# A change to a kernel

A Trainium2 kernel in raw Bass. Each change is traced through the code before it is run; then its result is given, and at the end why.

## The inputs

From the reference program:

~~~python
kernel_name = 'mk_gnn_preln_d4_gnn_r8_3bf275'
~~~

The reference program's inputs, by name, type and shape:

~~~text
x: float32 [6250, 64]
src: int32 [200000]
dst: int32 [200000]
edge_type_8: int32 [200000]
edge_weight: float32 [200000]
L0_gnn_w1: float32 [64, 64]
L0_gnn_b1: float32 [64]
L0_gnn_w2: float32 [64, 64]
L0_gnn_b2: float32 [64]
L1_gnn_W1: float32 [128, 64]
L1_gnn_b1: float32 [64]
L1_gnn_W2: float32 [64, 64]
L1_gnn_b2: float32 [64]
L2_gnn_W_self: float32 [64, 64]
L2_gnn_b_self: float32 [64]
L2_gnn_W_neigh: float32 [64, 64]
L2_gnn_b_neigh: float32 [64]
L3_gnn_basis1: float32 [4, 64, 64]
L3_gnn_comp1: float32 [8, 4]
L3_gnn_root1: float32 [64, 64]
L3_gnn_bias1: float32 [64]
L3_gnn_basis2: float32 [4, 64, 64]
L3_gnn_comp2: float32 [8, 4]
L3_gnn_root2: float32 [64, 64]
L3_gnn_bias2: float32 [64]
~~~

## The kernel

This version passes the check below. Parts that the changes do not touch are left out, as marked.

~~~python
import concourse.bass as bass
from concourse import mybir
from contextlib import ExitStack
N = 6250
E = 200000
D = 64
T = 8
NB = 4
P = 128
J = 50
NPAD = P * J
ST = 2
GH = 2
G = ST * GH
SH = P * GH
SC = ST * SH
K = 8
KD = 4
NI = -(-E // (SC * K))
NS = NI * K
EP = NS * SC
EH = EP // ST
NCH = NS * G
# ... lines 24 to 26 left out
HB = 16
HQ = 2
# ... lines 29 to 46 left out
MIDROW = (EH - SH * 2) * ST + (P - 1) * 2 * G + G + GH - 1
def gnn_kernel(nc, x, src, dst, typ, wgt, dst_row, prev_row, typ_row,
# ... lines 49 to 63 left out
    group_d = nc.dram_tensor("node_group_rows", [NS, P], f16).ap()
    sums_d = nc.dram_tensor("slot_sums", [NPAD + SLOTS, AW], f32).ap()
    with ExitStack() as ctx:
# ... lines 67 to 70 left out
        src_i = sb("src_i", [P, NCH + K * G], i32)
        srct_i = sb("srct_i", [P, NCH + K * G], i32)
# ... lines 73 to 105 left out
        grp = sb("node_groups", [P, NS])
        nodes = sb("nodes_in_groups", [P, NS])
        grp_id = sb("group_ids", [P, JA, P], f16)
        node_id = sb("node_ids", [P, JB])
        grows = sb("group_rows", [P, K, P], f16)
        picked = sb("picked_nodes", [P, D, JB])
        ident = sb("ident", [P, P])
# ... lines 113 to 119 left out
        pair = sb("pair", [P, ST])
# ... lines 121 to 130 left out
        idx = sb("idx", [P, K, G], i32)
        gat = sb("gat", [P, K, GH, ST, D])
        flags = sb("flags", [P, 2, KD, SH], bf16)
        keep = flags[:, 0, :, :]
        typb = flags[:, 1, :, :]
        keep8 = flags[:, :, :, :].rearrange("p r k n -> p (r k) n")
        dmp = sb("dmp", [P, KD, ST, GH, D])
        scn = sb("scn", [P, 2, SH])
        group_t = scn[:, :, :].rearrange("p b n -> p (b n)")[0:NS // 4, 0:2 * P].bitcast(f16)
        row_h = sb("row_half", [P, J])
        row_u = sb("row_edge", [P, J])
        row_q = sb("row_pair", [P, J])
        row_k = sb("row_superchunk", [P, J])
        cross = sb("cross", [P, J])
        mid = sb("mid", [P, D])
        share = sb("share", [P, JG, D])
        crow = [sb(f"crow{n}", [P, P]) for n in range(2)]
        oh = sb("oh", [P, 2, HB // HQ, P, HQ], f16)
        ol = sb("ol", [P, 2, HB // HQ, CW, HQ], f16)
        fst = sb("first_targets", [CP, CK])
        fst_k = sb("first_steps", [CP, CK])
        fst_g = sb("first_groups", [CP, HB])
        fst_u = sb("first_places", [CP, HB])
        chunk_n = sb("chunk_numbers", [CP, CK])
        step_n = sb("step_numbers", [P, NGRP])
        place_n = sb("place_in_window", [P, 1])
        mk, nx, sc_c, sc_w, sc_t = (sb(f"steps_{n}", [P, NGRP]) for n in ("marked", "next", "chunk", "window", "trash"))
        chunk_i = sb("chunk_index", [P, NGRP], i32)
        slot_i = sb("slot_index", [P, NGRP, 2], i32)
        keep_t = sb("keep_transposed", [NGRP, P], bf16)
        klm = sb("masked_sources", [P, CH])
        keys = sb("step_keys", [P, 3, P], f16)
        slr = sb("slot_rows", [P, 2, AW])
        slt = sb("slot_scans", [AW, 2, P])
        chk = gat[:, 0:2, :, :, :].rearrange("p k g t d -> p (k g t d)")
        cst = gat[:, :, :, :, :].rearrange("p (b x) g t d -> p b (x g t d)", b=2)
        srw = dmp[:, 0:2, :, :, :].rearrange("p k t g d -> p k (t g d)")[:, :, 0:AW]
        cuts = [KD * G * AW] + [2 * G * D] * 2 + [2 * SH] * 5
        shared = sb("shared", [P, max(sum(cuts), 2 * 5 * T * D)])
        at = [sum(cuts[:n]) for n in range(len(cuts))]
        axe = shared[:, 0:cuts[0]].rearrange("p (k t g d) -> p k t g d", k=KD, t=ST, g=GH)
        axf, axl = (shared[:, a:a + c].rearrange("p (b g t d) -> p b g t d", b=2, g=GH, t=ST)
                    for a, c in zip(at[1:3], cuts[1:3]))
        fil, fit, tpr, hsm, zed = (shared[:, a:a + c].rearrange("p (b n) -> p b n", b=2)
                              for a, c in zip(at[3:], cuts[3:]))
        ysl = shared[:, 0:2 * 5 * T * D].rearrange("p (b j n) -> p b j n", b=2, j=5)
        wprod = shared[:, 0:T * NB * D].rearrange("p (t b o) -> p t b o", t=T, b=NB)
        row_t = shared[:, 0:NCH]
        keep_r = shared[:, NCH:NCH + NCH // 2].bitcast(bf16)
# ... lines 180 to 186 stand in the diff
            return ps[:, 1024 * n:1024 * n + JG * D]
        s_edge = sem("edges_loaded")
        s_x = sem("x_loaded")
        s_row = sem("rows_loaded")
        s_w = sem("weights_loaded")
        s_const = sem("constants_made")
        s_zs = sem("zero_tiles_made")
        s_zero = sem("spread_table_zeroed")
        s_rowd = sem("flag_rows_written")
        s_flag = sem("flag_rows_made")
        s_v = sem("vector_chain")
        s_oh = sem("source_onehots_made")
        s_hist = sem("source_batches_counted")
        s_fst = sem("first_targets_loaded")
        s_split = sem("sources_split")
        s_fld = sem("edge_fields_made")
        s_foh = sem("first_onehots_made")
        s_fmk = sem("first_steps_marked")
        s_mkc = sem("marks_copied")
        s_stp = sem("steps_summed")
        s_val = sem("slot_rows_chosen")
        s_sel = sem("slot_rows_spread")
        s_tbl = sem("step_tables_made")
        s_kpt = sem("step_keeps_made")
        s_kpd = sem("step_keeps_written")
        s_kpl = sem("step_keeps_loaded")
        s_ctt = sem("chunk_fields_transposed")
        s_cte = sem("chunk_fields_kept")
        s_ctd = [sem(f"chunk_table_written{b}") for b in range(2)]
        s_x3 = sem("features_split")
        s_chk = sem("chunk_rows_gathered")
        s_klm = sem("sources_masked")
        s_kt = sem("step_keys_transposed")
        s_key = sem("step_keys_kept")
        s_soh = sem("step_onehots_made")
        s_stb = sem("step_banks_multiplied")
        s_acc = sem("step_banks_kept")
        s_blk = sem("blocks_multiplied")
        s_sum = sem("block_terms_summed")
# ... lines 226 to 251 left out
        s_gat = [sem(f"rows_gathered{k}") for k in range(K)]
        s_scl = sem("rows_scaled")
        s_turn = sem("rows_transposed")
        s_scan = sem("superchunks_scanned")
        s_back = sem("scans_transposed_back")
        s_evac = sem("scan_rows_evacuated")
        s_dump = [sem(f"scan_rows_dumped{h}") for h in range(KD // 2)]
        s_keep = [sem(f"keep_loaded{h}") for h in range(KD // 2)]
        s_axe = [sem(f"spread_rows_loaded{h}") for h in range(KD // 2)]
# ... lines 261 to 286 left out
        s_go_pe = sem("products_begun")
        s_fin = sem("result_ready")
        s_out = sem("result_written")
        MLP = 1
        PADDED = [s for s in range(NS - K, NS) if EH + s * SH >= E]
# ... lines 292 to 294 left out
        IDXF = NS + K
        def nth(q):
            return q - 1
# ... lines 298 to 330 left out
        def since(eng, semaphore, value):
            if not isinstance(value, int) or value > 0:
                eng.wait_ge(semaphore, value)
        def steps(eng, count, per, body, lag=0, tail=0):
# ... lines 335 to 337 left out
            with eng.Fori(PEEL, count - tail) as i:
                for k in range(per):
                    body(i * per + k, i, k, lambda n: True)
            for i in range(count - tail, count):
                for k in range(per):
                    body(per * i + k, i, k, lambda n: True)
            for k in range(lag):
                body(per * count + k, count, k, lambda n, k=k: n > k)
        def eights(eng, body, lag=0, tail=0):
            def unit(c, n, live):
                body(c * K + n, c, n, live)
            for n in range(K):
                unit(0, n, lambda m, n=n: n >= m)
            with eng.Fori(1, NI - tail) as c:
                for n in range(K):
                    unit(c, n, lambda m: True)
            for c in range(NI - tail, NI):
                for n in range(K):
                    unit(c, n, lambda m: True)
            for n in range(lag):
                unit(NI, n, lambda m, n=n: m > n)
        def lagged(c, n, lag):
            return (c if n >= lag else c - 1), (n - lag) % K
        def flags_loaded(q, h, i):
            return 32 * (nth(q) * NI + (NI if q > MLP else 0) + i)
# ... lines 363 to 374 left out
        def by_dma(q, n):
            return G - (n in BY_PRODUCT[q]), (GH - (n in BY_PRODUCT[q])) * (NS - K + n in PADDED)
        def gathered(q, s, c, n):
            done = sum(NI * by_dma(o, n)[0] - by_dma(o, n)[1] for o in range(1, q))
            per, left_out = by_dma(q, n)
            return 16 * (done + (c + 1) * per - left_out * is_at(s, NS - K + n))
# ... lines 381 to 383 left out
        def place(s, c, n, ahead):
            c1, n1 = c + (n + ahead) // K, (n + ahead) % K
            return s + ahead, c1, n1, not isinstance(s, int) or s + ahead < NS
        def product_bank(q, n):
            return bank(7 if q == MLP else 6 + n % 2, JB * D)
        def picked_until(q, c, n):
            if q == MLP:
                return products_until(q, c, n)
            return products_until(q, c, n - 1) if n else products_until(q, c, 0) - (K - 1 in BY_PRODUCT[q])
# ... lines 393 to 400 left out
        def _(sp):
# ... lines 402 to 427 left out
            for h in range(ST):
# ... lines 429 to 433 left out
            for t in range(ST):
                for a in range(4):
                    n = 4 * t + a
                    sp.wait_ge(s_cte, 2 * n + 2)
                    rows = ctab[(t * NS + a * (NS // 4)) * 2:(t * NS + (a + 1) * (NS // 4)) * 2, :]
                    sp.dma_start(rows.rearrange("(s u) n -> s (u n)", u=2), cst[0:NS // 4, n % 2, :]).then_inc(s_ctd[n % 2], 16)
# ... lines 440 to 457 left out
            def load_flags(s, h, n_rows, w):
                slots = keep8[:, KD * h:KD * h + KD, :] if n_rows == 1 else flags[:, :, 2 * h:2 * h + 2, :]
                for n in range(ST):
                    row = flags_d[0:n_rows, bass.ds(n * EH + s * SH, w * SH)][None, :, :].to_broadcast([D, n_rows, w * SH])
# ... lines 462 to 465 left out
                    sp.dma_start(to, row).then_inc(s_keep[h], 16)
# ... lines 467 to 470 left out
            def load_groups(c, h):
                rows = group_d[bass.ds(c * K + h * KD, KD), :].rearrange("k e -> (k e)")[None, :].to_broadcast([P, KD * P])
                sp.dma_start(grows[:, KD * h:KD * h + KD, :].rearrange("p k e -> p (k e)"), rows).then_inc(s_grl[h], 16)
            def edge_pass(q):
                if BY_PRODUCT[q]:
                    sp.wait_ge(s_grd, 16)
                    since(sp, s_msk, products_until(q, 0, 0))
# ... lines 478 to 481 left out
                for h in range(2):
# ... lines 483 to 485 left out
                    else:
                        load_flags(KD * h, h, 1, KD)
                def within(s):
                    return not isinstance(s, int) or s < NS
                def step(s, c, n, live):
                    if q != MLP and n % KD == 0 and live(KD) and within(s + KD):
                        sp.wait_ge(s_scan, nth(q) * NS + s)
                        load_flags(s + KD, 1 - n // KD, 1, KD)
                    if q == MLP and n % 2 == 0 and within(s + KD):
                        sp.wait_ge(s_axc, s + 2)
                        load_spread(s + KD, n // 2 % 2)
                    if q == MLP and n % 2 and within(s - 1 + KD):
                        sp.wait_ge(s_scan, nth(q) * NS + s + 1)
                        load_flags(s - 1 + KD, n // 2 % 2, 2, 2)
                    if BY_PRODUCT[q] and n % KD == KD - 1 and (not isinstance(c, int) or c + 1 < NI):
                        since(sp, s_msk, products_until(q, c, n + 1))
                        load_groups(c + 1, n // KD)
                eights(sp, step, 0, 1)
# ... lines 504 to 518 left out
            for h in range(KD // 2):
                sp.wait_ge(s_keep[h], flags_loaded(NPASS, h, 0))
            sp.wait_ge(s_out, 16 * NG)
        @block.gpsimd
        def _(pool):
# ... lines 524 to 535 left out
            nc.gpsimd.memset(ident[:, :], 0.0)
            nc.gpsimd.memset(lower[:, :], 0.0).then_inc(s_const, 1)
            pool.wait_ge(s_const, 1)
            nc.gpsimd.affine_select(out=ident[:, :], in_=ident[:, :], compare_op=ALU.not_equal, fill=1.0,
# ... lines 540 to 551 left out
            for n in range(ST):
# ... lines 553 to 595 left out
            for b in range(2):
                pool.wait_ge(s_ctd[b], 16 * 2 * ST)
# ... lines 598 to 606 left out
            def edge_pass(q):
# ... lines 608 to 613 left out
                def step(s, c, k, live):
                    pool.wait_ge(s_idx, nth(q) * IDXF + s + 1)
                    since(pool, s_turn, nth(q) * NS + s - (K - 1))
                    pool.sem_inc(s_go_pool, 1)
                    for g in range(G):
                        if any(is_at(s, unit) for unit in PADDED) and g % ST == ST - 1:
                            continue
                        if k in BY_PRODUCT[q] and g == G - 1:
                            continue
                        nc.gpsimd.indirect_dma_start(gat[:, k, g // ST, g % ST, :], None, table[:, :],
                                                     bass.IndirectOffsetOnAxis(ap=idx[:, k, g:g + 1], axis=0)
                                                     ).then_inc(s_gat[k], 16)
                eights(pool, step, tail=1)
                for h in range(KD // 2):
# ... lines 628 to 643 left out
        def _(act):
# ... lines 645 to 651 left out
            roots = [0]
            def root(c=slice(0, J)):
                roots[0] += 1
                act.wait_ge(s_sq, roots[0])
                nc.scalar.activation(st[1][:, c], st[0][:, c], ACT.Sqrt).then_inc(s_rt, 1)
            def keep_transposed(name, g):
                c = ORDER_T.index((name, g))
                act.wait_ge(s_lt, c + 1)
                since(act, s_lm, features_used(c))
                nc.scalar.copy(tsl[:, c % 2, :], wide(c % 2)).then_inc(s_lc, 1)
            def typed(m, g, some=range(JG)):
                for j in range(g * JG + some[0], g * JG + some[-1] + 1):
                    act.wait_ge(s_ym, m * J + j + 1)
                    y = j // 5
                    since(act, s_yd[y % 2], 16 * (m * NG + y // 2))
                    nc.scalar.copy(ysl[:, y % 2, j % 5, :], bank(4 + j % 2)).then_inc(s_ya, 1)
            def group(g):
                return slice(g * JG, g * JG + JG)
            def edge_pass(q):
                lag = 3 if q == MLP else 1
                def step(s, c, n, live):
                    b, k = n % 2, n % KD
                    if q == MLP and live(0):
                        act.wait_ge(s_axe[k // 2], 16 * (c * 2 + n // KD + 1))
                        since(act, s_turn, nth(q) * NS + s - 1)
                        for to, first in ((axf, 0), (axl, T)):
                            last = nc.scalar.copy(to[:, b, :, :, :].rearrange("p g t d -> p t g d"),
                                                  axe[:, k, :, :, first:first + D])
                        last.then_inc(s_axc, 1)
                    if q == MLP and live(2):
                        act.wait_ge(s_mlp, s - 1)
                        act.wait_ge(s_wsum, s - 1)
                        since(act, s_scan, nth(q) * NS + s - 3)
                        nc.scalar.activation(zed[:, b, :], bank(6, SH), ACT.Relu,
                                             bias=eb2[:, 0:1]).then_inc(s_zed, 1)
                        nc.scalar.copy(inv_s[:, bass.ds((s - 2) * G, G)], bank(6)[:, SH:SH + G]).then_inc(s_wev, 1)
                    if q == MLP and live(1):
                        act.wait_ge(s_hsum, s)
                        nc.scalar.activation(hsm[:, 1 - b, :], hsm[:, 1 - b, :], ACT.Relu).then_inc(s_relu, 1)
# ... lines 691 to 700 stand in the diff
                            act.dma_start(scans[bass.ds((s - lag - 1) * SC, 2 * SC), :].rearrange("(p r) d -> p (r d)", p=P),
                                          dmp[:, k1 - 1:k1 + 1, :, :, :].rearrange("p k t g d -> p (k t g d)")
                                          ).then_inc(s_dump[k1 // 2], 16)
                eights(act, step, lag)
            root()
            for n in range(4 * ST):
                for g in range(GH):
                    m = GH * n + g
                    act.wait_ge(s_ctt, m + 1)
                    since(act, s_ctd[n % 2], 16 * (n // 2))
                    nc.scalar.copy(cst[0:NS // 4, n % 2, :].rearrange("s (u f g e) -> s u f g e", u=2, f=NF, g=GH)[:, :, :, g, :],
                                   bank(4 + m % 4)[0:NS // 4, :].rearrange("s (f u e) -> s u f e", u=2, f=NF)
                                   ).then_inc(s_cte, 1)
            act.wait_ge(s_grt, 1)
            nc.scalar.copy(group_t, bank(1)[0:NS // 4, :]).then_inc(s_grk, 1)
            root()
            act.wait_ge(s_rowd, 32)
            def keep_keys(g, h, live):
                act.wait_ge(s_kt, g + 1)
                if live:
                    act.wait_ge(s_soh, 8 * g + 4 * h - 4)
                nc.scalar.copy(keys[:, :, h * BS:h * BS + BS],
                               bank(6, 3 * P).rearrange("p (f u) -> p f u", f=3)[:, :, h * BS:h * BS + BS]).then_inc(s_key, 1)
            def keep_slot_rows(b, h, live):
                act.wait_ge(s_bbk, b + 1)
                if live is not None:
                    act.wait_ge(s_slot[h], 16 * live)
                nc.scalar.copy(srw[:, h, :], bank(7, AW)).then_inc(s_srw, 1)
            keep_keys(0, 0, False)
            def group_of_steps(g, live, more):
                for n in range(8):
                    h = n // 4
                    for r in range(4):
                        act.wait_ge(s_stb, 32 * g + 4 * n + r + 1)
                        if n % 4 == 0 and r == 0 and live(1):
                            act.wait_ge(s_blk, 2 * g + h - 1)
                        i0 = n % 4 * HB + 4 * r
                        nc.scalar.copy(acc[h].rearrange("p j (s i) -> p j s i", s=WN)[:, :, :, i0:i0 + 4],
                                       bank(r, 4 * CW).rearrange("p (u j s) -> p j s u", u=4, s=WN)).then_inc(s_acc, 1)
# ... lines 740 to 792 left out
        def _(dve):
            v = nc.vector
            chained, roots = [0], [0]
            def link(ins):
                chained[0] += 1
                ins.then_inc(s_v, 1)
                dve.wait_ge(s_v, chained[0])
# ... lines 800 to 846 left out
            last_chunks = fa.rearrange("p (s g) -> p s g", g=G)[:, :, G - 1]
# ... lines 848 to 861 left out
            def step_onehots(ahead):
# ... lines 863 to 870 left out
                onehots(oh[0:CP, b, :, :, :], iota_hi[0:CP, :, :], fst_u[:, :])
# ... lines 872 to 909 left out
            def count_sources(s, i, k, live):
                b = k % 2
                since(dve, s_hist, s - 1)
                onehots(oh[:, b, :, :, :], iota_hi[:, :, :], hi_s[:, bass.ds(s * HB, HB)])
# ... lines 914 to 926 left out
            dve.wait_ge(s_ctt, GH * 4 * ST)
# ... lines 928 to 933 left out
            def fill_index(q):
                v.tensor_copy(idx[:, :, :].rearrange("p k g -> p (k g)"), idx_tab[q][:, 0:K * G]).then_inc(s_idx, K)
# ... lines 936 to 938 left out
            for n in range(ST):
# ... lines 940 to 954 left out
            def mask_sources(g):
                dve.wait_ge(s_chk, 16 * (g + 1))
                since(dve, s_kt, g)
# ... lines 958 to 979 left out
            def group_of_steps(g, live, more):
                for n in range(8):
# ... lines 982 to 986 left out
                    for to, ids, f in ((oh[:, b, :, :, :], iota_hi[:, :, :], 0),
# ... lines 988 to 1001 left out
            dense(dve, group_of_steps, last_blocks)
            def split_table(q):
                rows = ws if q == MLP else hs
                since(dve, s_tab, 16 * NG * min(q, 2))
                def by_group(a):
                    return a[:, :, :].rearrange("p (a b) d -> p a d b", b=JB)
                for n in range(3):
                    last = v.tensor_copy(x3p[:, n, :, :, :], by_group(rows))
                    if n < 2:
                        link(last)
                        link(v.tensor_tensor(by_group(hs), by_group(rows), x3p[:, n, :, :, :], ALU.subtract))
                        rows = hs
                last.then_inc(s_x3p, 1)
            def mask_groups(q, s, c, n):
                if n not in BY_PRODUCT[q]:
                    return
                h = n // KD
                dve.wait_ge(s_grl[h], 16 * (product_loads(q) + c + 1))
                since(dve, s_pgt, products_until(q, c, n - 1) if n else products_until(q, c, 0) - (K - 1 in BY_PRODUCT[q]))
                v.tensor_tensor(masks[:, n % 2, :, :], grows[:, n, :].unsqueeze(1).to_broadcast([P, JA, P]),
                                grp_id[:, :, :], ALU.is_equal).then_inc(s_msk, 1)
            def pick_nodes(q, s, c, n):
                if n not in BY_PRODUCT[q]:
                    return
                dve.wait_ge(s_pgt, products_until(q, c, n + 1))
                since(dve, s_turn, nth(q) * NS + s - (K - 1))
                since(dve, s_pick, products_until(q, c, n))
                v.scalar_tensor_tensor(out=picked[:, :, :], in0=node_id[:, :].unsqueeze(1).to_broadcast([P, D, JB]),
                                       scalar=nodes[:, bass.ds(s, 1)],
                                       in1=product_bank(q, n).rearrange("p (d b) -> p d b", b=JB),
                                       op0=ALU.is_equal, op1=ALU.mult).then_inc(s_chosen, 1)
                dve.wait_ge(s_chosen, products_until(q, c, n + 1))
                v.tensor_reduce(out=gat[:, n, GH - 1, ST - 1, :], in_=picked[:, :, :], axis=AX.X,
                                op=ALU.add).then_inc(s_pick, 1)
            def edge_pass(q):
                scale = wgt_tab[q]
                if BY_PRODUCT[q]:
                    split_table(q)
                    for s in range(3):
# ... lines 1041 to 1047 stand in the diff
                    link(v.tensor_copy(fit[:, 1, SH - 1:SH], ps[:, 512 * 6 + 1:512 * 6 + 2]))
                def step(s, c, n, live):
                    b = n % 2
                    if live(0):
                        dve.wait_ge(s_gat[n], gathered(q, s, c, n))
                        v.tensor_copy(idx[:, n, :], idx_tab[q][:, bass.ds((s + K) * G, G)]).then_inc(s_idx, 1)
                        if n in BY_PRODUCT[q] and scale is not None:
                            dve.wait_ge(s_pick, products_until(q, c, n + 1))
                        if scale is not None:
                            rows4 = gat[:, n, :, :, :].rearrange("p g t d -> p (g t) d")
                            v.tensor_tensor(rows4, rows4,
                                            scale[:, bass.ds(s * G, G)].unsqueeze(2).to_broadcast([P, G, D]),
                                            ALU.mult).then_inc(s_scl, 1)
                    if q == MLP and live(0):
                        s1, c1, n1, there = place(s, c, n, 1)
                        if there:
                            pick_nodes(q, s1, c1, n1)
                        dve.wait_ge(s_turn, nth(q) * NS + s + 1)
                        dve.wait_ge(s_keep[n // 2 % 2], flags_loaded(q, n // 2 % 2, c * 2 + n // KD + 1))
                        since(dve, s_fil, s)
                        v.tensor_tensor_scan(fil[:, b, :], keep[:, n % KD, :], bank(4 + b, SH),
                                             fil[:, 1 - b, SH - 1:SH], ALU.mult, ALU.add)
                        v.tensor_tensor_scan(fit[:, b, :], keep[:, n % KD, :], bank(4 + b)[:, SH:2 * SH],
                                             fit[:, 1 - b, SH - 1:SH], ALU.mult, ALU.add).then_inc(s_fil, 1)
                        dve.wait_ge(s_fil, s + 1)
                        since(dve, s_mlp, s - 1)
                        v.tensor_tensor(hsm[:, b, :], bank(b, SH), fil[:, b, :], ALU.add).then_inc(s_hsum, 1)
                        since(dve, s_wsum, s - 1)
# ... lines 1076 to 1082 stand in the diff
                            values, kept, op = zed[:, 1 - b, :], keep[:, n1 % KD, :], ALU.max
                        else:
                            dve.wait_ge(s_turn, nth(q) * NS + s)
                            dve.wait_ge(s_keep[n1 // KD], flags_loaded(q, n1 // KD, c1 + 1))
                            values, kept, op = bank(1 - b, SH), keep8[:, n1, :], ALU.add
                        since(dve, s_scan, nth(q) * NS + s - 1)
                        since(dve, s_back, nth(q) * NS + s - 2)
                        v.tensor_tensor_scan(scn[:, 1 - b, :], kept, values,
                                             scn[:, b, SH - 1:SH], ALU.mult, op).then_inc(s_scan, 1)
                    if live(0):
                        for ahead, work in ((1, pick_nodes), (3, mask_groups)):
# ... lines 1094 to 1100 stand in the diff
            v.tensor_tensor_scan(csum[:, :], ones[:, :], deg[:, :], 0.0, ALU.mult, ALU.add).then_inc(s_tot, 1)
            link(v.tensor_scalar(dmask[:, :], deg[:, :], 1.0, None, ALU.min))
            dve.wait_ge(s_pre, 1)
            link(v.tensor_copy(pre[:, :], bank(6, 1)))
            link(v.tensor_scalar(csum[:, :], csum[:, :], pre[:, 0:1], None, ALU.add))
            def whole(result, scale, step):
                link(v.tensor_scalar(result, result, scale, -(step - 1) / (2.0 * step), ALU.mult, ALU.add))
                link(v.tensor_scalar(result, result, ROUND, None, ALU.add))
                link(v.tensor_scalar(result, result, ROUND, None, ALU.subtract))
            def row_of(result, e):
                link(v.tensor_scalar(row_h[:, :], e, float(EH), None, ALU.is_ge))
                link(v.scalar_tensor_tensor(out=row_u[:, :], in0=row_h[:, :], scalar=-float(EH), in1=e,
                                            op0=ALU.mult, op1=ALU.add))
                link(v.tensor_copy(row_q[:, :], row_u[:, :]))
                whole(row_q[:, :], 1.0 / (2 * SH), 2 * SH)
                link(v.scalar_tensor_tensor(out=row_u[:, :], in0=row_q[:, :], scalar=-2.0 * SH, in1=row_u[:, :],
                                            op0=ALU.mult, op1=ALU.add))
                link(v.tensor_scalar(row_k[:, :], row_u[:, :], float(SH), None, ALU.is_ge))
                link(v.scalar_tensor_tensor(out=row_u[:, :], in0=row_k[:, :], scalar=-float(SH), in1=row_u[:, :],
                                            op0=ALU.mult, op1=ALU.add))
                link(v.scalar_tensor_tensor(out=row_h[:, :], in0=row_h[:, :], scalar=float(GH), in1=row_u[:, :],
                                            op0=ALU.mult, op1=ALU.add))
                link(v.scalar_tensor_tensor(out=row_h[:, :], in0=row_k[:, :], scalar=float(G), in1=row_h[:, :],
                                            op0=ALU.mult, op1=ALU.add))
                link(v.scalar_tensor_tensor(out=row_h[:, :], in0=row_q[:, :], scalar=2.0 * SC, in1=row_h[:, :],
                                            op0=ALU.mult, op1=ALU.add))
                whole(row_u[:, :], 1.0 / GH, GH)
                return v.scalar_tensor_tensor(out=result, in0=row_u[:, :], scalar=float(2 * G - GH), in1=row_h[:, :],
                                              op0=ALU.mult, op1=ALU.add)
            link(v.tensor_scalar(st[2][:, :], csum[:, :], -1.0, 0.0, ALU.add, ALU.max))
            row_of(end_i[:, :], st[2][:, :]).then_inc(s_endi, 1)
            link(v.tensor_tensor(st[2][:, :], csum[:, :], deg[:, :], ALU.subtract))
            link(row_of(st[2][:, :], st[2][:, :]))
            link(v.tensor_tensor(st[2][:, :], st[2][:, :], nid[:, :], ALU.subtract))
            link(v.tensor_tensor(st[2][:, :], st[2][:, :], dmask[:, :], ALU.mult))
            link(v.tensor_tensor(start_i[:, :], st[2][:, :], nid[:, :], ALU.add))
            link(v.tensor_tensor(cross[:, :], csum[:, :], deg[:, :], ALU.subtract))
            link(v.tensor_scalar(cross[:, :], cross[:, :], float(EH), None, ALU.is_lt))
            link(v.scalar_tensor_tensor(out=cross[:, :], in0=csum[:, :], scalar=float(EH), in1=cross[:, :],
# ... lines 1140 to 1148 left out
            for t in range(NG + 2):
# ... lines 1150 to 1161 left out
                if 0 <= t - 2 < NG:
# ... lines 1163 to 1165 left out
                    dve.sem_inc(s_sprd, 1)
                    dve.sem_inc(s_tabrdy, 1)
# ... lines 1168 to 1186 left out
            dve.sem_inc(s_lin, NG)
# ... lines 1188 to 1205 left out
            dve.sem_inc(s_lin, NG)
# ... lines 1207 to 1216 left out
            dve.sem_inc(s_lin, NG)
# ... lines 1218 to 1226 left out
        def _(pe):
            pe.wait_ge(s_const, 2)
            for ahead in range(2):
                pe.wait_ge(s_foh, ahead + 1)
                for c in range(CK):
                    last = nc.tensor.matmul(bank(1)[:, ahead * P:ahead * P + NGRP], oh[0:CP, ahead, c // HQ, :, c % HQ],
# ... lines 1233 to 1238 left out
            nc.tensor.transpose(bank(2)[0:NGRP, 2 * P:3 * P], mk[:, :], ident[:, :]).then_inc(s_stp, 1)
            pe.wait_ge(s_val, 1)
            for h in range(2):
                for n in range(WN):
                    last = nc.tensor.matmul(bank(3)[n * BS:n * BS + BS, h * NGRP:h * NGRP + NGRP],
                                            ident[:, h * BS:h * BS + BS], sc_t[:, :], start=True, stop=True)
            last.then_inc(s_sel, 1)
            def count_sources(s, i, k, live):
                b = k % 2
                pe.wait_ge(s_oh, s + 1)
                for c in range(HB):
                    last = nc.tensor.matmul(bank(0, J), oh[:, b, c // HQ, :, c % HQ], ol[:, b, c // HQ, 0:J, c % HQ],
# ... lines 1251 to 1253 left out
            steps(pe, NHB // 2, 2, count_sources, tail=1)
            pe.wait_ge(s_grp, 1)
            for a in range(4):
                last = nc.tensor.transpose(bank(1)[0:NS // 4, a * P:a * P + P], grp[:, a * (NS // 4):(a + 1) * (NS // 4)],
                                           ident[:, :])
            last.then_inc(s_grt, 1)
            pe.wait_ge(s_fld, 1)
            for n in range(4 * ST):
                t, a = n // 4, n % 4
                for g in range(GH):
                    m = GH * n + g
                    since(pe, s_cte, m - 3)
                    for f, rows in enumerate((f_win, f_src, f_col, f_typ)):
                        last = nc.tensor.transpose(bank(4 + m % 4)[0:NS // 4, f * P:f * P + P],
                                                   rows.rearrange("p (s g t) -> p g t s", g=GH, t=ST)
                                                   [:, g, t, a * (NS // 4):(a + 1) * (NS // 4)], ident[:, :])
                    last.then_inc(s_ctt, 1)
            def turn_keys(g, live):
# ... lines 1272 to 1274 left out
                for f, rows in enumerate((klm[:, :], chk[:, 2 * CH:3 * CH], chk[:, 3 * CH:4 * CH])):
                    last = nc.tensor.transpose(bank(6)[:, f * P:f * P + P], rows, ident[:, :])
# ... lines 1277 to 1290 left out
            def turn_sums(b, h):
                pe.wait_ge(s_sum, b + 1)
                nc.tensor.transpose(bank(4 + h)[0:AW, 2 * P:3 * P], slr[:, h, :], ident[:, :]).then_inc(s_fwd, 1)
            def turn_scans(b, h, live):
# ... lines 1295 to 1297 left out
                nc.tensor.transpose(bank(7, AW), slt[:, h, :],
                                    ident[0:AW, 0:AW]).then_inc(s_bbk, 1)
            turn_keys(0, False)
            pe.wait_ge(s_x3, 1)
            def group_of_steps(g, live, more):
                for n in range(8):
                    h, b = n // 4, n % 2
                    pe.wait_ge(s_soh, 8 * g + n + 1)
                    for r in range(4):
                        if live(1) or n > 0:
                            pe.wait_ge(s_acc, 32 * g + 4 * n + r - 3)
                        for c in range(4 * r, 4 * r + 4):
                            last = nc.tensor.matmul(bank(r)[:, c % 4 * CW:c % 4 * CW + CW], oh[:, b, c // HQ, :, c % HQ],
# ... lines 1311 to 1331 left out
            def turn(name, g, rows):
# ... lines 1333 to 1338 left out
                since(pe, s_lc, c - 1)
                for q in range(JG // 2):
                    last = nc.tensor.transpose(wide(c % 2)[:, q * P:q * P + P],
                                               rows[:, g * JG + 2 * q:g * JG + 2 * q + 2, :].rearrange("p j d -> p (j d)"),
                                               ident[:, :])
                last.then_inc(s_lt, 1)
            def multiply(name, g, features=None):
# ... lines 1346 to 1348 left out
                since(pe, s_le, slot_read(key))
# ... lines 1350 to 1356 left out
                    if g + 1 < NG:
                        turn(name, g + 1, rows)
                    multiply(name, g)
            def typed(m, g):
                c = ORDER_T.index((f"y{m}", g))
                pe.wait_ge(s_lc, c + 1)
                for j in range(g * JG, g * JG + JG):
                    since(pe, s_ya, m * J + j - 1)
                    q = (j - g * JG) // 2
                    last = nc.tensor.matmul(bank(4 + j % 2), tsl[:, c % 2, q * P:q * P + P],
                                            wz[m][:, j % 2, :], start=True, stop=True)
                    last.then_inc(s_ym, 1)
                pe.wait_ge(s_ym, m * J + g * JG + JG)
                pe.sem_inc(s_lm, 1)
            def edge_pass(q):
                mlp = q == MLP
                lag = 2 if mlp else 1
                scaled = sum(w is not None for w in wgt_tab[:q])
                def by_edge(a, g):
                    return a.rearrange("d (p g) -> d g p", g=GH)[:, g, :]
                def multiply_rows(s, c, n, groups=range(JA)):
                    if n not in BY_PRODUCT[q]:
                        return
                    if groups[0] == 0:
                        pe.wait_ge(s_msk, products_until(q, c, n + 1))
                        since(pe, s_pick, picked_until(q, c, n))
                    for a in groups:
                        for t in range(3):
                            last = nc.tensor.matmul(product_bank(q, n), masks[:, n % 2, a, :],
                                                    x3p[:, t, a, :, :].rearrange("p d b -> p (d b)"),
                                                    start=a == 0 and t == 0, stop=a == JA - 1 and t == 2)
                    if groups[-1] == JA - 1:
                        last.then_inc(s_pgt, 1)
                def multiply_some(s, c, k, live, groups):
                    s1, c1, n1, there = place(s, c, k, 2)
                    if live(0) and there:
                        multiply_rows(s1, c1, n1, groups)
                if BY_PRODUCT[q]:
# ... lines 1395 to 1400 stand in the diff
                        if wgt_tab[q] is not None:
                            pe.wait_ge(s_scl, scaled * NS + s + 1)
                        else:
                            pe.wait_ge(s_gat[k], gathered(q, s, c, k))
                            if k in BY_PRODUCT[q]:
                                pe.wait_ge(s_pick, products_until(q, c, k + 1))
                        if mlp:
                            since(pe, s_hsum, s - 1)
                        else:
                            since(pe, s_scan, nth(q) * NS + s - 1)
                        pe.sem_inc(s_go_pe, 1)
                        for g in range(GH):
                            last = nc.tensor.transpose(by_edge(bank(b, SH), g),
                                                       gat[:, k, g, :, :].rearrange("p t d -> p (t d)"), ident[:, :])
                        if mlp:
                            pe.wait_ge(s_axc, s + 1)
                            since(pe, s_tpr, s - 1)
                            pe.sem_inc(s_go_pe, 1)
                            for to, rows in ((bank(4 + b, SH), axf), (bank(4 + b)[:, SH:2 * SH], axl)):
                                for g in range(GH):
                                    last = nc.tensor.transpose(by_edge(to, g), rows[:, b, g, :, :].rearrange("p t d -> p (t d)"),
                                                               ident[:, :])
                        last.then_inc(s_turn, 1)
                    multiply_some(s, c, k, live, range(0, 4 if mlp else 5))
                    if mlp and live(1):
                        pe.wait_ge(s_relu, s)
                        since(pe, s_wev, s - 1)
                        pe.sem_inc(s_go_pe, 1)
                        nc.tensor.matmul(bank(6, SH), bd["w2"][:, :], hsm[:, 1 - b, :],
                                         start=True, stop=True).then_inc(s_mlp, 1)
                        pe.wait_ge(s_tpr, s)
                        for g in range(GH):
                            last = nc.tensor.matmul(bank(6)[:, SH + ST * g:SH + ST * g + ST], by_edge(tpr[:, 1 - b, :], g),
                                                    pair[:, :], start=True, stop=True)
                        last.then_inc(s_wsum, 1)
                    if mlp:
                        multiply_some(s, c, k, live, range(4, 7))
                    if live(lag):
                        b1 = (k - lag) % 2
                        pe.wait_ge(s_scan, nth(q) * NS + s - lag + 1)
                        since(pe, s_evac, nth(q) * NS + s - lag - 1)
                        pe.sem_inc(s_go_pe, 1)
                        for g in range(GH):
                            last = nc.tensor.transpose(bank(2 + b1)[:, g * P:g * P + P],
# ... lines 1445 to 1451 stand in the diff
                if t < NG:
                    turn("g1", t, ws)
                if 0 <= t - 1 < NG:
                    turn("g2", t - 1, hs)
                if t < NG:
                    multiply("g1", t)
                if 0 <= t - 2 < NG:
                    turn("ab", t - 2, hs)
                if 0 <= t - 1 < NG:
                    multiply("g2", t - 1)
                if 0 <= t - 2 < NG:
                    multiply("ea", t - 2, "ab")
                    multiply("eb", t - 2, "ab")
            pe.wait_ge(s_le, plain_until("eb"))
            pe.wait_ge(s_cross, 1)
            for n in range(2):
                last = nc.tensor.matmul(ps[:, 512 * 6 + n:512 * 6 + n + 1], crow[n][:, :], ones[:, 0:1],
                                        start=True, stop=True)
            last.then_inc(s_crs, 1)
            edge_pass(1)
            products("sf", hs)
            pe.wait_ge(s_le, plain_until("sf"))
            edge_pass(2)
            for t in range(NG + 1):
                if t > 0:
                    turn("y0", t - 1, hs)
                if t < NG:
                    turn("ng", t, ws)
                    multiply("ng", t)
                if t > 0:
                    typed(0, t - 1)
            products("r1", hs)
            pe.wait_ge(s_le, plain_until("r1"))
            pe.wait_ge(s_ya, J)
            edge_pass(3)
            for g in range(NG):
                turn("y1", g, hs)
                typed(1, g)
            products("r2", hs)
# ... lines 1491 to 1493 left out
def kernel(**inputs):
# ... lines 1495 to 1501 left out
    def by_superchunk(row):
        return _np.ascontiguousarray(row.reshape(ST, NS, P, GH).transpose(2, 1, 3, 0).reshape(P, NCH))
# ... lines 1504 to 1506 left out
    before = _np.concatenate([_np.full(1, -1, dst.dtype), dst[:-1]])
# ... lines 1508 to 1528 left out
~~~

## The check

Each version is built for the chip and then run in the instruction-level simulator with its race detector on. The run must end, and the outputs must be finite and agree with the reference within bounds. A version can fail by a data race, a semaphore race, a deadlock, NaN or inf, wrong values, a read of memory that it has not written, or a refusal by the build. The simulator fills memory that was never written with NaN and refuses most reads of bytes that still belong to an earlier tile.

## Change 1, to the kernel above

~~~diff
--- before.py
+++ after.py
@@ -180,7 +180,12 @@
         typ_r = shared[:, 2 * NCH:2 * NCH + NCH // 2].bitcast(bf16)
         acc = [a.bitcast(bf16).rearrange("p (j n) -> p j n", j=J + T)
                for a in (shared[:, 0:aw], big[:, x3w:x3w + aw])]
+        scr = oh[:, :, :, :, :].rearrange("p b q w i -> p (b q w i)").bitcast(f32).rearrange("p (n e) -> p n e", n=K)
         ps = ctx.enter_context(nc.psum_tensor("ps", [P, 8 * 512], f32))
+        def turned(n):
+            return ps[:, SH * n:SH * n + SH]
+        def turned_back(n):
+            return ps[:, SH * (K + n):SH * (K + n) + SH]
         def bank(n, w=512):
             return ps[:, 512 * n:512 * n + w]
         def wide(n):
@@ -691,10 +696,11 @@
                     if live(lag):
                         c1, n1 = lagged(c, n, lag)
                         k1 = n1 % KD
-                        act.wait_ge(s_back, nth(q) * NS + s - lag + 1)
+                        act.wait_ge(s_back, nth(q) * NS + s - lag + (2 - n1 % 2 if q > 2 else 1))
                         since(act, s_dump[k1 // 2], 16 * (nth(q) * NI * 2 + c1 * 2 + n1 // KD))
                         nc.scalar.copy(dmp[:, k1, :, :, :],
-                                       bank(2 + k1 % 2, G * D).rearrange("p (g t d) -> p t g d", g=GH, t=ST)
+                                       (turned_back(n1) if q > 2 else bank(2 + k1 % 2, G * D)
+                                        ).rearrange("p (g t d) -> p t g d", g=GH, t=ST)
                                        ).then_inc(s_evac, 1)
                         if k1 % 2:
                             act.wait_ge(s_evac, nth(q) * NS + s - lag + 1)
@@ -1041,7 +1047,7 @@
                         mask_groups(q, s, 0, s)
                         if s == 0:
                             pick_nodes(q, 0, 0, 0)
-                link(v.memset(scn[:, 1, SH - 1:SH], 0.0))
+                link(v.memset((scr[:, K - 1, :] if q > 2 else scn[:, 1, :])[:, SH - 1:SH], 0.0))
                 if q == MLP:
                     dve.wait_ge(s_crs, 1)
                     v.tensor_copy(fil[:, 1, SH - 1:SH], bank(6, 1))
@@ -1076,7 +1082,15 @@
                         v.scalar_tensor_tensor(out=tpr[:, b, :], in0=typb[:, n % KD, :], scalar=typc[:, 0:1],
                                                in1=fit[:, b, :], op0=ALU.is_equal, op1=ALU.mult
                                                ).then_inc(s_tpr, 1)
-                    if live(1):
+                    if q > 2 and live(KD):
+                        c1, n1 = lagged(c, n, KD)
+                        dve.wait_ge(s_turn, nth(q) * NS + s - KD + 2 - n1 % 2)
+                        dve.wait_ge(s_keep[n1 // KD], flags_loaded(q, n1 // KD, c1 + 1))
+                        since(dve, s_scan, nth(q) * NS + s - KD)
+                        since(dve, s_back, nth(q) * NS + s - KD - K + 1)
+                        v.tensor_tensor_scan(scr[:, n1, :], keep8[:, n1, :], turned(n1),
+                                             scr[:, (n1 - 1) % K, SH - 1:SH], ALU.mult, ALU.add).then_inc(s_scan, 1)
+                    if q <= 2 and live(1):
                         c1, n1 = lagged(c, n, 1)
                         if q == MLP:
                             dve.wait_ge(s_zed, s)
@@ -1094,7 +1108,7 @@
                             s1, c1, n1, there = place(s, c, n, ahead)
                             if there and not (q == MLP and ahead == 1):
                                 work(q, s1, c1, n1)
-                eights(dve, step, 1, tail=1)
+                eights(dve, step, KD if q > 2 else 1, tail=1)
             dve.wait_ge(s_ax, 16)
             link(v.tensor_copy(cnt[:, :, :], ax[:, :, D:AW]))
             link(v.tensor_reduce(out=deg[:, :], in_=cnt[:, :, :], axis=AX.X, op=ALU.add))
@@ -1395,6 +1409,28 @@
                     pe.wait_ge(s_x3p, sum(len(BY_PRODUCT[o]) > 0 for o in range(1, q + 1)))
                     for s in range(2):
                         multiply_rows(s, 0, s)
+                def step_of_four(s, c, k, live):
+                    if k % KD != KD - 1:
+                        return
+                    if live(0):
+                        pe.wait_ge(s_scl, scaled * NS + s + 1)
+                        since(pe, s_scan, nth(q) * NS + s - (K - 1))
+                        pe.sem_inc(s_go_pe, 1)
+                        for n in range(k - KD + 1, k + 1):
+                            for g in range(GH):
+                                last = nc.tensor.transpose(by_edge(turned(n), g),
+                                                           gat[:, n, g, :, :].rearrange("p t d -> p (t d)"), ident[:, :])
+                            last.then_inc(s_turn, 1)
+                    if live(KD):
+                        pe.wait_ge(s_scan, nth(q) * NS + s - KD + 1)
+                        since(pe, s_evac, nth(q) * NS + s - KD - (K - 1))
+                        pe.sem_inc(s_go_pe, 1)
+                        for m in range(KD):
+                            n = (k + 1 + m) % K
+                            for g in range(GH):
+                                last = nc.tensor.transpose(turned_back(n)[:, g * P:g * P + P], by_edge(scr[:, n, :], g),
+                                                           ident[:, :])
+                            last.then_inc(s_back, 1)
                 def step(s, c, k, live):
                     b = k % 2
                     if live(0):
@@ -1445,7 +1481,10 @@
                                                        by_edge(scn[:, b1, :], g), ident[:, :])
                         last.then_inc(s_back, 1)
                     multiply_some(s, c, k, live, range(7 if mlp else 5, JA))
-                eights(pe, step, lag, tail=1)
+                if q > 2:
+                    eights(pe, step_of_four, KD, tail=1)
+                else:
+                    eights(pe, step, lag, tail=1)
             pe.wait_ge(s_tot, 1)
             nc.tensor.matmul(bank(6, 1), lower[:, :], csum[:, J - 1:J], start=True, stop=True).then_inc(s_pre, 1)
             for t in range(NG + 2):
~~~

### Trace

1. The hunks in order.
 - Views: `scr` is `oh` seen as f32, with K slots. `turned(n)` and `turned_back(n)` are 256-column pieces of `ps`.
 - ACT: for `q > 2` the `s_back` threshold changes, and the copy source becomes `turned_back(n1)`.
 - DVE memset: for `q > 2` the carry seed moves to `scr[:, 7, 255]`.
 - DVE scan: for `q > 2` it lags KD=4 units, reads `turned`, writes `scr`, and waits on `s_turn`, `s_keep`, `s_scan`, `s_back`.
 - DVE `eights` lag becomes 4.
 - PE: new `step_of_four` with `s_scl`, `s_scan`, `s_turn`, `s_evac`, `s_back`.
 - PE `eights` chooses it for `q > 2`.

2. Shapes. `oh` holds 2·8·128·2 = 4096 f16, which is 2048 f32, and K·SH = 8·256 = 2048. The split `(n e)` with n=8 gives e=256. `turned(0..7)` covers columns 0..2047, banks 0..3, two units a bank. `turned_back(0..7)` covers 2048..4095, banks 4..7. No output crosses a bank, and no SBUF is added. TensorE reads SBUF and writes PSUM; the scan has one PSUM tensor input (`turned`) and one SBUF input (`keep8`). All are legal.

3. PE trip ends. At c=0, k=3: `live(0)` is true and `live(4)` is 3>=4, false. At k=7 both hold. In the epilogue `unit(NI, n)`, n=3: `live(0)` is 0>3, false; `live(4)` is true. Slots are `(k+1+m) % K`: k=7 gives 0..3 and k=3 gives 4..7. With s=NS+3 the last four units NS-4..NS-1 go to slots 4..7. Each unit has one `then_inc(s_turn, 1)` and one `then_inc(s_back, 1)`, so each adds NS a pass and later `nth(q) * NS` bases still fit.

4. Can PE overwrite `turned` while DVE reads the same bank? At s=11 units 8..11 go to banks 0,1; `since(pe, s_scan, ... s - (K - 1))` asks 4, so units 0..3 are scanned. Units 4..7 sit in banks 2,3. In the other direction, scanning unit 0 waits `s - KD + 2 - n1 % 2` = 2, so both units of bank 0 are written before the first read; unit 1 also waits for 2. The Trainium skill's bank × quadrant collision is excluded by those waits.

5. `turned_back` against ACT. At s=15 PE writes units 8..11 into banks 4,5 after `s_evac` >= 15-4-7 = 4, so 0..3 have been copied. ACT for unit u waits u+2 if even, u+1 if odd: both units of a bank again. The last pair NS-2, NS-1 waits for NS, which the epilogue reaches. Closed.

6. `scr` reuse. Unit 8 at DVE s=12 writes slot 0 after `s_back` >= 12-4-8+1 = 1, so unit 0 was transposed back. Its carry is `scr[:, 7, 255]` of unit 7, ordered by `since(dve, s_scan, ... s - KD)` = 8. For unit 0 the carry is the memset, which `link` waits for. The other slots are written before they are read. PE reads units 0..3 after `s_scan` >= 7-4+1 = 4. Closed.

7. Does a cycle of waits form? DVE s=0..3 scales; PE k=3 then turns 0..3. DVE s=4..7 scales 4..7 and scans 0..3. PE k=7 needs scale 8 and turns 4..7, then needs scan 4, which DVE gives at s=7. DVE s=8 scans unit 4 with `s_turn` >= 6, already on its way. PE s=11 needs scale 12, then scan 8, given at DVE s=11. Pool's unit 8 needs `s_turn` >= 1 and unit 12 needs 5; turns 0..3 and 4..7 supply them. The 12 scales PE wants at s=11 need gathers 8..11, which need turns 1..4. Progress continues; in the epilogue DVE scans n=0..3 and PE closes at n=3.

8. Keep flags. `lagged(c, n, KD)` at n=4 gives (c,0), at n=0 gives (c-1,4). Half `n1 // KD` and `c1 + 1` match the loads. SP at s=4 loads units 8..11 into half 0 after `s_scan` = 4, reached at DVE s=7; unit 8 is scanned at s=12. No early overwrite, no cycle.

9. Pass boundaries. PE waits `s_le` for r1 and `s_ya` J before `edge_pass(3)`, so banks 4,5 of `typed` and the printed products are drained. The `turn` pieces in banks 0..3 have been copied, since `typed` waits `s_lc`. Pass 2's evacuations precede these copies on ACT's FIFO. After pass 3, `typed(1, ...)` writes banks 4,5, which ACT now reads late in the pass; its wait on `s_lc` follows an ACT copy issued after all those evacuations. The banks 0..3 that `turn("y1")` writes were drained: the final PE group waited for all NS scans.

10. If the omitted lines run a further pass with `q > 2`, the thresholds still fit: its s=3 asks `s_scan` NS-4 of the previous pass (slots 0..3), its unit 0 asks `s_back` NS-7, its s=7 asks `s_evac` NS-4. Each is exactly the last tenant of the slot. The memset of slot 7's column rewrites bytes PE read in the last trip; its ordering would rest on omitted DVE work that consumes the earlier pass's dumped scans.

11. Product rows. `step_of_four` never calls `multiply_some` and always waits `s_scl`, so it needs `BY_PRODUCT[3]` empty and `wgt_tab[3]` set. Both definitions are left out. `split_table` knows only `ws` or `hs` and `min(q, 2)` table writes, while pass 3 reads typed y tables; emptiness fits this. `inv_s`, made in pass 1 from type-matched counts, fits as the relation weight for typed passes. These are inferences.

12. Other users of `oh`. The printed ones are the one-hot stages, finished before the passes: `step_onehots`, `count_sources`, `group_of_steps`. A hidden view alive in pass 3 cannot be excluded, but none is printed.

13. Weighing: no printed wait is off by one. The riskiest access is DVE reading `turned(n1)` while PE fills the neighbouring half of that bank; `s_turn` with `2 - n1 % 2` and `s_scan` with `s - (K - 1)` close it. What remains are the omitted tables of step 11 and possible views of `oh`. The forecast is a pass.

Verdict before the run: it passes the check (chance of passing: 82 in 100).

### Result

The version passed the check. It also gave the right result on a Trainium2 chip.

## Why change 1 passed

A near version failed with a data race:

~~~text
PsumBankConflict: PSUM bank conflict (core 0): DVE READ(ps) and the earlier PE WRITE(ps) both use PSUM bank 0, partitions 0-31, and nothing orders them: the earlier instruction is PE instruction #30726 and engine DVE is only synchronized with PE instructions through #30724.
Prior Instruction I-12770 :  PE Matmult out=[dt.float32@ps_set+257:[[4096, 128], [2, 128]]] in=[dt.float32@ident_set:[[128, 128], [1, 128]], dt.float32@gat_set+384:[[2048, 128], [1, 128]]] start_tensor_calc=True stop_tensor_calc=True is_transpose=True tile_size=(128, 128) tile_position=(0, 0)  update:S[rows_transposed]++1
[cut]
~~~

From that version to this one:

~~~diff
--- before.py
+++ after.py
@@ -697,5 +697,5 @@
                         c1, n1 = lagged(c, n, lag)
                         k1 = n1 % KD
-                        act.wait_ge(s_back, nth(q) * NS + s - lag + 1)
+                        act.wait_ge(s_back, nth(q) * NS + s - lag + (2 - n1 % 2 if q > 2 else 1))
                         since(act, s_dump[k1 // 2], 16 * (nth(q) * NI * 2 + c1 * 2 + n1 // KD))
                         nc.scalar.copy(dmp[:, k1, :, :, :],
@@ -1085,5 +1085,5 @@
                     if q > 2 and live(KD):
                         c1, n1 = lagged(c, n, KD)
-                        dve.wait_ge(s_turn, nth(q) * NS + s - KD + 1)
+                        dve.wait_ge(s_turn, nth(q) * NS + s - KD + 2 - n1 % 2)
                         dve.wait_ge(s_keep[n1 // KD], flags_loaded(q, n1 // KD, c1 + 1))
                         since(dve, s_scan, nth(q) * NS + s - KD)
~~~

The easiest place to break is two units sharing a PSUM bank. `turned(n)` is 256 columns wide and a bank holds 512, so units 0 and 1 both lie in bank 0. PE now writes four units in a row, raising `s_turn` after each one. The DVE scan of an even unit u must therefore wait for u+2, not u+1. The line `s - KD + 2 - n1 % 2` gives that: 2 for unit 0 and 2 for unit 1.

The near version waited `s - KD + 1`, which is 1 for unit 0. Its message fits. The PE write at `ps_set+257`, read from `gat_set+384`, is the `g=1` transpose of unit 1 (256 is the start of `turned(1)`; 384 = 256 + 128). DVE is ordered only through #30724, two instructions before #30726; that is the end of unit 0, since each unit has two transposes. The DVE reader is likely the scan of `turned(0)`.

The Trainium skill's PSUM page gives the rule: two engines may not use one bank and quadrant at once, even at different columns. Overwriting is kept off by `s_scan` with `s - (K - 1)`.

The ACT line has the same shape for `turned_back`, where banks 4 to 7 hold two units each. No printed run shows its old form failing.

The trace in hindsight. The forecast was right. Step 4 decided it: `s_turn` of 2 before either half of bank 0 is read, and scans 0 to 3 before units 8 to 11 are written. Step 5 did the same for ACT. Recounted, no number in the steps is false. One reason in step 9 falls short: `products("r1", hs)` turns pieces into banks 0 to 3 after the last `typed(0, ...)`, so the wait of `typed` on `s_lc` does not cover them. They rest on the left-out waits in `multiply` and on the wait on `s_le`; the conclusion held.

Steps 9 to 12 leaned on left-out lines. Step 11 guessed that `BY_PRODUCT[3]` is empty and `wgt_tab[3]` is set. The pass supports the second, because `step_of_four` always waits on `s_scl`, and fits the first. No conflict from a hidden view of `oh` appeared in the run. The meaning step 11 gave to `inv_s` remains inference.

To carry over. When a producer starts writing several units in a burst and two units share a PSUM bank, check that the reader waits for the last unit written in that bank, not only for the unit it reads.
